# A change to a kernel

A Trainium2 kernel in raw Bass. Each change is traced through the code before it is run; then its result is given, and at the end why.

## The inputs

From the reference program:

~~~python
kernel_name = 'mk_gnn_resnorm_d1_gnn_r8_7d9113'
_drawn_inputs = setup_inputs
def setup_inputs(seed: int=0):
    np.random.seed(seed)
    _w = jnp.asarray
    def _rec_inputs():
        import jax
        import jax.numpy as jnp
        _gk = jax.random.key(seed)
        x = -0.000202 + 1 * jax.random.normal(jax.random.fold_in(_gk, 1), (6250, 128), jnp.float32)
        src = jax.random.randint(jax.random.fold_in(_gk, 2), (100000,), 0, 6250, jnp.int32)
        dst = jax.random.randint(jax.random.fold_in(_gk, 3), (100000,), 0, 6250, jnp.int32)
        _o = jnp.argsort(dst, stable=True)
        src = src[_o]
        dst = dst[_o]
        edge_attr_10 = 0.000254407 + 0.99978 * jax.random.normal(jax.random.fold_in(_gk, 11), (100000, 10), jnp.float32)
        return (x, src, dst, edge_attr_10)
    x, src, dst, edge_attr_10 = _rec_inputs()
    def _L0_gnn_setup():
        import jax, jax.numpy as jnp
        import numpy as np
        N_NODES = 6250
        N_EDGES = 100000
        NODE_DIM = 128
        EDGE_DIM = 10
        IN_DIM = 2 * NODE_DIM + EDGE_DIM
        BN_EPS = 1e-05
        key = jax.random.key(seed)
        ks = jax.random.split(key, 8)
        h = jax.random.normal(ks[0], (N_NODES, NODE_DIM), dtype=jnp.float32)
        edge_index = jax.random.randint(ks[1], (2, N_EDGES), 0, N_NODES, dtype=jnp.int64)
        edge_feat = jax.random.normal(ks[2], (N_EDGES, EDGE_DIM), dtype=jnp.float32)
        scale = 1.0 / np.sqrt(IN_DIM)
        gate_w = jax.random.normal(ks[3], (IN_DIM, NODE_DIM), dtype=jnp.float32) * scale
        gate_b = jax.random.normal(ks[4], (NODE_DIM,), dtype=jnp.float32) * scale
        cand_w = jax.random.normal(ks[5], (IN_DIM, NODE_DIM), dtype=jnp.float32) * scale
        cand_b = jax.random.normal(ks[6], (NODE_DIM,), dtype=jnp.float32) * scale
        bn_gamma = jnp.ones((NODE_DIM,), dtype=jnp.float32)
        bn_beta = jnp.zeros((NODE_DIM,), dtype=jnp.float32)
        return {'h': h, 'edge_index': edge_index, 'edge_feat': edge_feat, 'gate_w': gate_w, 'gate_b': gate_b, 'cand_w': cand_w, 'cand_b': cand_b, 'bn_gamma': bn_gamma, 'bn_beta': bn_beta}
    _L0_gnn_all = _L0_gnn_setup()
    _L0_gnn_in = {k: v for k, v in _L0_gnn_all.items() if k in ('gate_w', 'gate_b', 'cand_w', 'cand_b', 'bn_gamma', 'bn_beta')}
    del _L0_gnn_all
    return {'x': x, 'src': src, 'dst': dst, 'edge_attr_10': edge_attr_10, 'L0_gnn_gate_w': _L0_gnn_in['gate_w'], 'L0_gnn_gate_b': _L0_gnn_in['gate_b'], 'L0_gnn_cand_w': _L0_gnn_in['cand_w'], 'L0_gnn_cand_b': _L0_gnn_in['cand_b'], 'L0_gnn_bn_gamma': _L0_gnn_in['bn_gamma'], 'L0_gnn_bn_beta': _L0_gnn_in['bn_beta']}
def setup_inputs(seed=0):
    import zlib
    import numpy as np
    out = dict(_drawn_inputs(seed))
    spreads = {'L0_gnn_bn_gamma': (1.0, 0.2), 'L0_gnn_bn_beta': (0.0, 0.1)}
    factors = {'L0_gnn_gate_b': 8.0, 'L0_gnn_cand_b': 8.0}
    for name, (base, spread) in spreads.items():
        noise = np.random.default_rng([zlib.crc32(name.encode()), seed]).standard_normal(out[name].shape)
        drawn = base * np.exp(spread * noise) if base else spread * noise
        out[name] = jnp.asarray(drawn.astype(out[name].dtype))
    for name, factor in factors.items():
        out[name] = (out[name] * factor).astype(out[name].dtype)
    return out
~~~

## The kernel

This version passes the check below. Parts that the changes do not touch are left out, as marked.

~~~python
from contextlib import ExitStack
import concourse.bass as bass
from concourse import mybir
P = 128
ALU = mybir.AluOpType
ACT = mybir.ActivationFunctionType
F32 = mybir.dt.float32
BF16 = mybir.dt.bfloat16
I32 = mybir.dt.int32
U32 = mybir.dt.uint32
AX_X = mybir.AxisListType.X
BN_EPS = 1e-5
LN_EPS = 1e-5
def gnn_kernel(nc, x, src, dst, edge_attr, gate_w, gate_b, cand_w, cand_b, gamma, beta, out):
    N, D = x.shape
    E, A = edge_attr.shape
    D2 = 2 * D
    NB = -(-N // P)
    LAST = N - (NB - 1) * P
    assert D == P and NB % 2 == 1 and NB % 7 == 0
    CH = 17
    EP = -(-E // (P * 2 * CH)) * 2 * CH
    TAIL = E - (P - 1) * EP
    assert 0 < TAIL <= EP
    STAGES = EP // CH
    STAGES1 = 8
    COLS = [(0, STAGES1 * CH), (STAGES1 * CH, EP)]
    EARLY = NB - (STAGES - STAGES1)
    assert STAGES % 2 == 0 and STAGES1 % 2 == 0 and EARLY >= 4
    K = 6 * A
    LO = K
    KR = K + 4
    DST = KR // 2 - 1
    REC = KR // 2
    assert 2 * KR == P and N < 1 << 14
    G = 4
    RING = 4
    OHR = 8
    tiles = (E + NB * (P - 1)) // P
    GROUPS = -(-tiles // (G * OHR)) * OHR
    T = GROUPS * G
    ITERS = GROUPS // OHR
    GROWS = G * P
    SPARE = T * P
    assert EP - TAIL <= P
    GH = G.bit_length() - 1
    FILL = 8
    FROWS = T // FILL
    NCH = 7
    CB = NB // NCH
    CW = CB * D
    PE_BLOCKS = 16
    PE_SQUARES = 24
    LN_LAG = 5
    ACT_OUT = 5
    with ExitStack() as ctx:
        def sb(name, shape, dt=F32):
            return ctx.enter_context(nc.sbuf_tensor(name, shape, dt))
        def psum(name, shape, dt=F32):
            return ctx.enter_context(nc.psum_tensor(name, shape, dt))
        def sem(name):
            return ctx.enter_context(nc.semaphore(name))
        records = nc.dram_tensor("records", [SPARE + GROWS * P // G, REC], F32, kind="Internal").ap()
        dst_table = nc.dram_tensor("dst_table", [NB * P, D2], F32, kind="Internal").ap()
        ident = sb("ident", [P, P])
# ... lines 66 to 69 left out
        tile_iota = sb("tile_iota", [NB, T])
        w_src = sb("w_src", [P, D2])
        w_dst = sb("w_dst", [P, D2])
        w_edge = sb("w_edge", [A, D2])
        bias_row = sb("bias_row", [1, D2])
        w_parts = sb("w_parts", [A, 3, D2], BF16)
        w_stack = sb("w_stack", [P, 2, D2], BF16)
        ident_bf = sb("ident_bf", [P, P], BF16)
        minus_ident = sb("minus_ident", [P, P], BF16)
        gamma_row = sb("gamma_row", [1, D2])
        gb = sb("gb", [P, D2])
        ranking = sb("ranking", [P, 7 * EP])
        def rank_buf(k, dt=F32):
            return ranking[:, k * EP:(k + 1) * EP] if dt is F32 else ranking[:, k * EP:(k + 1) * EP].bitcast(dt)
        src_i, dst_i, lo_i, row_i = (rank_buf(k, I32) for k in range(4))
        lo_f, pos, spare = (rank_buf(k) for k in (4, 5, 6))
        hi_f = sb("hi_f", [P, EP], BF16)
        count = sb("count", [P, NB])
        first = sb("first", [P, NB])
        total_f = sb("total_f", [NB, 1])
        total_i = sb("total_i", [NB, 1], I32)
        block_tiles = sb("block_tiles", [NB, 1])
        block_end = sb("block_end", [NB, 1])
        tiles_below = sb("tiles_below", [NB, NB])
        begun = sb("begun", [NB, T])
        tile_block = sb("tile_block", [1, GROUPS, G])
        BITS = (NB - 1).bit_length()
        assert BITS * G <= 24
        packed = sb("packed", [1, GROUPS])
        group_blocks = sb("group_blocks", [1, GROUPS], I32)
        stage = sb("stage", [P, 2, CH, REC])
        stage_bf = stage[:, :, :, :].bitcast(BF16)
        stage_row = sb("stage_row", [P, 2, CH], I32)
        x_in = sb("x_in", [P, RING, D])
        x_t = sb("x_t", [P, 2, D])
        src_parts = sb("src_parts", [P, NB * 3 * D2], BF16)
        dst_out = sb("dst_out", [P, RING, D2])
        shared = sb("shared", [P, EP * A])
        attr = shared[:, :].rearrange("p (t a) -> p t a", a=A)
        rec = sb("rec", [P, RING, G, REC])
        rec_bf = rec[:, :, :, :].bitcast(BF16)
        assert RING * G * D2 + G * P <= 7 * EP
        hot_t = ranking[:, 7 * EP - G * P:].bitcast(BF16).rearrange("p (b n) -> p b n", b=2)
        dst_rows = ranking[:, 0:RING * G * D2].rearrange("p (r j d) -> p r j d", r=RING, j=G)
        hot = sb("hot", [P, OHR, G * P])
        assert FROWS * REC + 2 * D2 <= OHR * G * P
        fill = hot[:, :, :].rearrange("p u n -> p (u n)")[:, 0:FROWS * REC].rearrange("p (r c) -> p r c", c=REC)
        src_rest = hot[:, :, :].rearrange("p u n -> p (u n)")[:, OHR * G * P - 2 * D2:].rearrange("p (b d) -> p b d", b=2)
        attr_t = sb("attr_t", [P, 2, G // 2 * P], BF16)
        GW = G * D2
        z = shared[:, 0:2 * GW].rearrange("p (s w) -> p s w", s=2)
        neg = shared[:, 2 * GW:4 * GW].rearrange("p (s w) -> p s w", s=2)
        parts = shared[:, 4 * GW:6 * GW].rearrange("p (s w) -> p s w", s=2)
        message = shared[:, 6 * GW:7 * GW].rearrange("p (s w) -> p s w", s=2)
# ... lines 124 to 129 left out
        BUF = (0, 1, 0, 1, 0, 1, 2)
# ... lines 131 to 144 left out
        z_ps = psum("z_ps", [P, 2, GW])
# ... lines 146 to 148 left out
        def src_ps(b):
            return z_ps[:, b, 0:D2]
        def dst_ps(b):
            return z_ps[:, b, 512:512 + D2]
        def src_part(nb, k):
            return src_parts[:, bass.ds(nb * (3 * D2) + k * D2, D2)]
        S = {}
        def mk(*names):
            for n in names:
                S[n] = sem(n)
            return [S[n] for n in names]
        (src_loaded, dst_loaded, attr_loaded, weights_loaded, consts_ready, gate_turned) = mk(
            "src_loaded", "dst_loaded", "attr_loaded", "weights_loaded", "consts_ready", "gate_turned")
        (cleared, src_split, counted, rows_ready, base_ps, base_step) = mk(
            "cleared", "src_split", "counted", "rows_ready", "base_ps", "base_step")
        (packing, filled, taken_up, tile_blocks_ready, gb_ps, gb_ready) = mk(
            "packing", "filled", "taken_up", "tile_blocks_ready", "gb_ps", "gb_ready")
        scattered = [sem(f"scattered{i}") for i in range(2)]
        x_loaded = [sem(f"x_loaded{i}") for i in range(RING)]
        dst_stored = [sem(f"dst_stored{i}") for i in range(RING)]
        late_x_loaded = [sem(f"late_x_loaded{i}") for i in range(2)]
        late_dst_stored = [sem(f"late_dst_stored{i}") for i in range(2)]
        (x_turned, x_t_ready, maps_done, src_read, dst_read, rest_ready, middle_ready, low_ready) = mk(
            "x_turned", "x_t_ready", "maps_done", "src_read", "dst_read", "rest_ready", "middle_ready", "low_ready")
        (eq_done, scan_done, placed, idents_ready, w_cleared, w_split, w_stacked, attr_ps_ready, parts_staged) = mk(
            "eq_done", "scan_done", "placed", "idents_ready", "w_cleared", "w_split", "w_stacked", "attr_ps_ready", "parts_staged")
        rec_loaded = [sem(f"rec_loaded{i}") for i in range(RING)]
        gathered = [sem(f"gathered{i}") for i in range(RING)]
        (hot_ready, turned, hot_t_ready, z_done, z_added, logs_ready, parts_ready, gate_ready,
         message_ready, summed, agg_added) = mk(
            "hot_ready", "turned", "hot_t_ready", "z_done", "z_added", "logs_ready", "parts_ready",
            "gate_ready", "message_ready", "summed", "agg_added")
        (xs_loaded, x_beta_ready, part_sum, col_sum, mean_ready, centered, squared, part_sq, sq_sum, var_ready,
         rstd_ready, t_ready, f_abs, f_exp, f_log, softplus_x, y_ready, stats_ready, mv_ready, f_rstd, f_shift, newton_done, node_newton_done, node_product, var_sum, scaled, f_out, act_out,
         out_stored, nstep) = mk(
            "xs_loaded", "x_beta_ready", "part_sum", "col_sum", "mean_ready", "centered", "squared", "part_sq", "sq_sum",
            "var_ready", "rstd_ready", "t_ready", "f_abs", "f_exp", "f_log", "softplus_x", "y_ready", "stats_ready",
            "mv_ready", "f_rstd", "f_shift", "newton_done", "node_newton_done", "node_product", "var_sum", "scaled", "f_out", "act_out", "out_stored", "nstep")
        def newton_step(eng, engine, r, v, q, done, count):
            engine.tensor_tensor(q, v, r, ALU.mult).then_inc(done, 1)
            eng.wait_ge(done, count + 1)
            engine.tensor_tensor(q, q, r, ALU.mult).then_inc(done, 1)
            eng.wait_ge(done, count + 2)
            engine.tensor_scalar(q, q, -0.5, 1.5, ALU.mult, ALU.add).then_inc(done, 1)
            eng.wait_ge(done, count + 3)
            engine.tensor_tensor(r, r, q, ALU.mult).then_inc(done, 1)
            eng.wait_ge(done, count + 4)
        def after(eng, semaphore, value):
            if not isinstance(value, int) or value > 0:
                eng.wait_ge(semaphore, value)
        U = OHR
        def steps(eng, lag, step, count=GROUPS, peeled=1):
            for it in range(peeled):
                for u in range(U):
                    step(it * U, u)
            if peeled < count // U:
                with eng.Fori(peeled, count // U) as it:
                    for u in range(U):
                        step(it * U, u)
            for u in range(count % U + lag):
                step(count - count % U, u)
        def live(base, u, lag, count=GROUPS):
            return not isinstance(base, int) or 0 <= base + u - lag < count
        def fills(base, u, lag, inc):
            return base * (inc // RING) + ((u - lag) // RING + 1) * inc
        def blocks_of(engine, g):
            word = nc.values_load(group_blocks[0:1, bass.ds(g, 1)], engines=(engine,), min_val=0, max_val=(1 << BITS * G) - 1,
                                  skip_runtime_bounds_check_because="each block was capped before they were packed")
            return [((word >> (BITS * j)) & ((1 << BITS) - 1)).with_bounds(min_val=0, max_val=NB - 1) for j in range(G)]
        block = ctx.enter_context(nc.Block())
        @block.sync
        def _(sp):
# ... lines 221 to 223 left out
            def load_block(base, u):
                nb, r = base + u, u % RING
                after(sp, x_turned, nb - RING + 1)
                sp.dma_start(x_in[:, r, :], x[bass.ds(nb * P, P), :]).then_inc(x_loaded[r], 16)
            def store_block(base, u):
                nb, r = base + u - 6, (u - 6) % RING
                sp.wait_ge(dst_read, nb + 1)
                sp.dma_start(dst_table[bass.ds(nb * P, P), :], dst_out[:, r, :]).then_inc(dst_stored[r], 16)
            def blocks_step(base, u):
                if live(base, u, 0, EARLY):
                    load_block(base, u)
                if live(base, u, 6, EARLY):
                    store_block(base, u)
                if base == 0 and u == 5:
                    sp.wait_ge(cleared, 4)
                    sp.dma_start(shared[0:P - 1, :], edge_attr[0:(P - 1) * EP, :].rearrange("(p t) a -> p (t a)", t=EP)).then_inc(attr_loaded, 16)
                    sp.dma_start(shared[P - 1:P, 0:TAIL * A], edge_attr[(P - 1) * EP:E, :].rearrange("(p t) a -> p (t a)", p=1)).then_inc(attr_loaded, 16)
                    sp.dma_start(dst_i[0:P - 1, :], dst[0:(P - 1) * EP].rearrange("(p t) -> p t", t=EP)).then_inc(dst_loaded, 16)
                    sp.dma_start(dst_i[P - 1:P, 0:TAIL], dst[(P - 1) * EP:E].rearrange("(p t) -> p t", p=1)).then_inc(dst_loaded, 16)
# ... lines 243 to 248 left out
            def late_load(i, h, rows=P):
                nb = i * 2 + (EARLY + h)
                sp.wait_ge(x_turned, nb - 1)
                sp.dma_start(x_in[0:rows, h, :], x[bass.ds(nb * P, rows), :]).then_inc(late_x_loaded[h], 16)
            def late_store(i, h):
                nb = i * 2 + (EARLY + h)
                sp.wait_ge(dst_read, nb + 1)
                sp.dma_start(dst_table[bass.ds(nb * P, P), :], dst_out[:, h, :]).then_inc(late_dst_stored[h], 16)
            LATE = (NB - EARLY) // 2
            sp.wait_ge(x_turned, EARLY)
# ... lines 259 to 272 left out
            def load_records(base, u):
                g, r = base + u, u % RING
                after(sp, z_added, g - RING + 1)
                sp.dma_start(rec[:, r, :, :].rearrange("p j c -> p (j c)"),
                             rec_in[bass.ds(g, 1)].rearrange("g p w -> (g p) w")).then_inc(rec_loaded[r], 16)
            steps(sp, 0, load_records)
            sp.wait_ge(z_done, GROUPS)
            sp.dma_start(xs[:, 0:(NB - 1) * D].rearrange("p (b d) -> p b d", d=D),
                         x[0:(NB - 1) * P, :].rearrange("(b p) d -> p b d", p=P)).then_inc(xs_loaded, 16)
# ... lines 282 to 291 left out
        def _(pool):
            pool.iota(node_iota[:, :], pattern=[[1, P]], base=0, channel_multiplier=0,
                      allow_small_or_imprecise_dtypes=True).then_inc(consts_ready, 1)
            pool.iota(tile_iota[:, :], pattern=[[1, T]], base=0, channel_multiplier=0,
                      allow_small_or_imprecise_dtypes=True).then_inc(consts_ready, 1)
            pool.iota(pos[:, :], pattern=[[1, EP]], base=SPARE - TAIL, channel_multiplier=0,
                      allow_small_or_imprecise_dtypes=True).then_inc(consts_ready, 1)
            pool.memset(ones[:, :], 1.0).then_inc(consts_ready, 1)
            pool.memset(stage_bf[:, :, :, LO + 1:LO + 2], 0.0).then_inc(consts_ready, 1)
# ... lines 301 to 318 left out
            def split_table(base, u):
                s = base + u
                if live(base, u, 2, EARLY):
                    pool.wait_ge(src_read, s - 1)
                    pool.tensor_tensor(src_rest[:, u % 2, :], src_rest[:, u % 2, :], src_part(s - 2, 0), ALU.subtract).then_inc(rest_ready, 1)
                if live(base, u, 3, EARLY):
                    pool.wait_ge(middle_ready, s - 2)
                    pool.tensor_tensor(src_part(s - 3, 2), src_rest[:, (u - 3) % 2, :], src_part(s - 3, 1), ALU.subtract).then_inc(low_ready, 1)
# ... lines 327 to 336 left out
            def gather(g, r, it):
                pool.wait_ge(rec_loaded[r], it)
                pool.sem_inc(taken_up, 1)
                for j in range(G):
                    pool.indirect_dma_start(
                        out=dst_rows[:, r, j, :], out_offset=None, in_=dst_table,
                        in_offset=bass.IndirectOffsetOnAxis(ap=rec[:, r, j, DST:DST + 1].bitcast(I32), axis=0),
                    ).then_inc(gathered[r], 16)
            for r in range(RING):
                pool.wait_ge(dst_stored[r], 16 * ((EARLY - r - 1) // RING + 1))
# ... lines 347 to 351 left out
            def chunk(a, c):
                return a[:, c * CW:(c + 1) * CW]
            def node_scales(c):
                nodes = slice(c * CB, (c + 1) * CB)
                pool.wait_ge(mv_ready, 2 * c + 2)
                pool.wait_ge(f_rstd, 2 * c + 2)
                newton_step(pool, nc.gpsimd, node_rstd[:, nodes], node_var[:, nodes], node_newton[:, nodes], node_newton_done, 4 * c)
                pool.tensor_tensor(node_shift[:, nodes], node_mv[:, nodes, 0], node_rstd[:, nodes], ALU.mult).then_inc(node_product, 1)
                pool.wait_ge(node_product, c + 1)
                pool.tensor_scalar(node_shift[:, nodes], node_shift[:, nodes], -1.0, None, ALU.mult).then_inc(f_shift, 1)
            pool.wait_ge(xs_loaded, 32)
            pool.wait_ge(gb_ready, 1)
            for c in range(NCH):
                pool.tensor_tensor(chunk(x_beta, c).rearrange("p (b d) -> p b d", d=D), chunk(xs, c).rearrange("p (b d) -> p b d", d=D),
                                   gb[:, D:D2].unsqueeze(1).to_broadcast([P, CB, D]), ALU.add).then_inc(x_beta_ready, 1)
            for c in range(NCH):
                pool.wait_ge(f_log, c + 1)
                pool.tensor_tensor(chunk(sq, c), chunk(sq, c), chunk(xs, c), ALU.add).then_inc(softplus_x, 1)
                if c >= LN_LAG:
                    node_scales(c - LN_LAG)
# ... lines 372 to 374 left out
        def _(act):
# ... lines 376 to 381 left out
            act.dma_start(gamma_row[:, 0:D], gamma.rearrange("(a d) -> a d", a=1)).then_inc(weights_loaded, 16)
            act.dma_start(gamma_row[:, D:D2], beta.rearrange("(a d) -> a d", a=1)).then_inc(weights_loaded, 16)
            act.wait_ge(weights_loaded, 160)
            for w in (w_src, w_dst, w_edge, bias_row):
                nc.scalar.activation(w[:, 0:D], w[:, 0:D], ACT.Copy, scale=-1.0).then_inc(gate_turned, 1)
            act.wait_ge(cleared, 3)
            rec_fill = records[0:SPARE, :].rearrange("(i p r) c -> i p (r c)", p=P, r=FROWS)
            for i in range(FILL):
                act.dma_start(rec_fill[i], fill[:, :, :].rearrange("p r c -> p (r c)")).then_inc(filled, 16)
            def evacuate(base, u):
                s = base + u
                if live(base, u, 0, EARLY):
                    b = u % 2
                    act.wait_ge(x_turned, s + 1)
                    after(act, maps_done, s - 1)
                    nc.scalar.copy(x_t[:, b, :], sum_ps[:, b, 0:P]).then_inc(x_t_ready, 1)
                if live(base, u, 2, EARLY):
                    nb, b, r = s - 2, u % 2, (u - 2) % RING
                    act.wait_ge(maps_done, s - 1)
                    after(act, low_ready, s - 3)
                    nc.scalar.copy(src_rest[:, b, :], src_ps(b))
                    nc.scalar.copy(src_part(nb, 0), src_ps(b)).then_inc(src_read, 1)
                    if live(base, u, 2 + RING, EARLY + RING):
                        act.wait_ge(dst_stored[r], fills(base, u, 2 + RING, 16))
                    nc.scalar.copy(dst_out[:, r, :], dst_ps(b)).then_inc(dst_read, 1)
                if live(base, u, 3, EARLY):
                    act.wait_ge(rest_ready, s - 2)
                    nc.scalar.copy(src_part(s - 3, 1), src_rest[:, (u - 3) % 2, :]).then_inc(middle_ready, 1)
            steps(act, 3, evacuate, EARLY)
            act.wait_ge(dst_loaded, 32)
# ... lines 412 to 414 left out
                def part(first, copies, value):
                    act.wait_ge(attr_ps_ready, value)
                    nc.scalar.copy(stage_bf[:, h, :, first * A:(first + copies) * A].rearrange("p t (k a) -> p t k a", a=A),
                                   (attr_ps, hot_ps)[h][:, 0:CH * A].rearrange("p (t a) -> p t a", a=A).unsqueeze(2)
                                   .to_broadcast([P, CH, copies, A])).then_inc(parts_staged, 1)
# ... lines 420 to 425 left out
            def late_block(i, h, rows=P):
                nb = i * 2 + (EARLY - STAGES1 + h)
                act.wait_ge(x_turned, nb + 1)
                act.wait_ge(maps_done, nb)
                nc.scalar.copy(x_t[:, h, 0:rows], sum_ps[:, h, 0:rows]).then_inc(x_t_ready, 1)
                act.wait_ge(maps_done, nb + 1)
                act.wait_ge(low_ready, nb)
                nc.scalar.copy(src_rest[:, h, :], src_ps(h))
                nc.scalar.copy(src_part(nb, 0), src_ps(h)).then_inc(src_read, 1)
                after(act, late_dst_stored[h], i * 16 - STAGES1 // 2 * 16)
                nc.scalar.copy(dst_out[:, h, :], dst_ps(h)).then_inc(dst_read, 1)
                act.wait_ge(rest_ready, nb + 1)
                nc.scalar.copy(src_part(nb, 1), src_rest[:, h, :]).then_inc(middle_ready, 1)
            act.wait_ge(rows_ready, 1)
            for k in range(STAGES1):
                stage_columns(k * CH, k % 2, k // 2)
            act.wait_ge(rows_ready, 2)
            for r in range(RING):
                act.wait_ge(dst_stored[r], 16 * ((EARLY - r - 1) // RING + 1))
            def later_stages(i, last=P):
                for h in range(2):
                    stage_columns(i * (2 * CH) + h * CH, h, i)
                    late_block(i, h, last if h else P)
            later_stages(STAGES1 // 2)
            with act.Fori(STAGES1 // 2 + 1, STAGES // 2 - 1) as i:
                later_stages(i)
            later_stages(STAGES // 2 - 1, LAST)
            nc.scalar.preload_act_table_set("natural_log_exp_and_others")
            def step(base, u):
                s = base + u
                b = (u - 1) % 2
                def log_part(n, to, source, function, **scaling):
                    if live(base, u, 3):
                        act.wait_ge(*((logs_ready, s * 3 + (n - 9)) if n else (z_added, s - 2)))
                        nc.scalar.activation(to[:, b, :], source[:, b, :], function, **scaling).then_inc(logs_ready, 1)
                if live(base, u, 3):
                    after(act, parts_ready, s - 4)
                log_part(0, neg, z, ACT.Abs)
                if live(base, u, 1):
                    act.wait_ge(turned, s)
                    after(act, z_done, s - 2)
                    nc.scalar.copy(hot_t[:, b, :], hot_ps[:, :])
                log_part(1, neg, neg, ACT.Exp, scale=-1.0)
                if live(base, u, 1):
                    nc.scalar.copy(attr_t[:, b, :], attr_ps[:, 0:G // 2 * P]).then_inc(hot_t_ready, 1)
                log_part(2, neg, neg, ACT.Ln, bias=1.0)
                if live(base, u, 4):
                    b = (u - 4) % 2
                    act.wait_ge(parts_ready, s - 3)
                    gate = parts[:, b, :].rearrange("p (j d) -> p j d", d=D2)[:, :, 0:D]
                    nc.scalar.activation(gate, gate, ACT.Exp, scale=-1.0).then_inc(gate_ready, 1)
            steps(act, 4, step)
            for c in range(NCH):
                act.wait_ge(centered, c + 1)
                if c == 0:
                    act.wait_ge(col_sum, 1)
                nc.scalar.activation(sq[:, c * CW:(c + 1) * CW], agg[:, c * CW:(c + 1) * CW], ACT.Square).then_inc(squared, 1)
            act.wait_ge(var_ready, 1)
            nc.scalar.activation(rstd[:, :], var, ACT.Ln).then_inc(rstd_ready, 1)
            act.wait_ge(rstd_ready, 1)
            nc.scalar.activation(rstd[:, :], rstd[:, :], ACT.Exp, scale=-0.5).then_inc(rstd_ready, 1)
            act.wait_ge(sq_sum, 1)
            act.wait_ge(part_sq, 1)
            for c in range(NCH + LN_LAG + 1):
                if c < NCH:
                    part = sq[:, c * CW:(c + 1) * CW]
                    act.wait_ge(t_ready, c + 1)
                    nc.scalar.activation(part, agg[:, c * CW:(c + 1) * CW], ACT.Abs).then_inc(f_abs, 1)
                    act.wait_ge(f_abs, c + 1)
                    nc.scalar.activation(part, part, ACT.Exp, scale=-1.0).then_inc(f_exp, 1)
                    act.wait_ge(f_exp, c + 1)
                    nc.scalar.activation(part, part, ACT.Ln, bias=1.0).then_inc(f_log, 1)
                d = c - LN_LAG
                if 0 <= d < NCH:
# ... lines 500 to 502 left out
                    act.wait_ge(f_rstd, 2 * d + 1)
                    nc.scalar.activation(nodes, nodes, ACT.Exp, scale=-0.5).then_inc(f_rstd, 1)
                if 1 <= d:
                    act.wait_ge(f_shift, d)
# ... lines 507 to 512 left out
        def _(dve):
# ... lines 514 to 526 left out
            def count_seven(b0):
                for k in range(7):
                    b = b0 + k
                    after(dve, counted, b - 1 if k else b)
                    v.tensor_scalar(eqb[:, BUF[k], :], hi_f[:, :], node_iota[:, bass.ds(b, 1)], 0.0, ALU.is_equal, ALU.add,
                                    accum_out=count[:, bass.ds(b, 1)]).then_inc(counted, 1)
            count_seven(0)
            with dve.Fori(1, NB // 7) as i:
                count_seven(i * 7)
            v.tensor_scalar(lo_i[:, :], src_i[:, :], P - 1, None, ALU.bitwise_and).then_inc(src_split, 1)
            v.tensor_copy(ident_bf[:, :], ident[:, :]).then_inc(idents_ready, 1)
            v.tensor_scalar(minus_ident[:, :], ident[:, :], -1.0, None, ALU.mult).then_inc(idents_ready, 1)
            dve.wait_ge(src_split, 3)
            v.tensor_copy(lo_f[:, :], lo_i[:, :]).then_inc(src_split, 1)
            dve.wait_ge(base_ps, 1)
            v.tensor_scalar(total_f[:, :], attr_ps[0:NB, NB:NB + 1], float(P - 1), None, ALU.add).then_inc(base_step, 1)
            dve.wait_ge(base_step, 1)
            v.tensor_copy(total_i[:, :], total_f[:, :]).then_inc(base_step, 1)
# ... lines 545 to 550 left out
            dve.wait_ge(base_ps, 2)
            v.tensor_scalar(first[:, :], attr_ps[:, 256:256 + NB], float(P), -1.0, ALU.mult, ALU.add).then_inc(base_step, 1)
            v.tensor_copy(block_end[:, :], attr_ps[0:NB, 256 + NB:257 + NB]).then_inc(base_step, 1)
            dve.wait_ge(base_step, 7)
            v.tensor_tensor(first[:, :], first[:, :], attr_ps[:, 0:NB], ALU.add).then_inc(base_step, 1)
            v.tensor_scalar(begun[:, :], tile_iota[:, :], block_end[:, 0:1], None, ALU.is_ge).then_inc(base_step, 1)
            dve.wait_ge(base_step, 9)
            for n, (t0, t1) in enumerate(COLS):
                w = t1 - t0
                def equal(b, k):
                    v.tensor_scalar(eq[:, k, t0:t1], hi_f[:, t0:t1], node_iota[:, bass.ds(b, 1)], None,
                                    ALU.is_equal).then_inc(eq_done, 1)
                def place_seven(b0):
                    for k in range(7):
                        b, m = b0 + k, BUF[k]
                        dve.wait_ge(eq_done, b + (n * (NB + 1) + 1))
                        v.tensor_tensor_scan(cum[:, m, t0:t1], eq[:, m, t0:t1], eq[:, m, t0:t1], first[:, bass.ds(b, 1)],
                                             ALU.add, ALU.bypass).then_inc(scan_done, 1)
                        after(dve, placed, b + n * NB)
                        equal(b + 1, BUF[(k + 1) % 7])
                        dve.wait_ge(scan_done, b + (n * NB + 1))
                        v.tensor_scalar(first[:, bass.ds(b, 1)], cum[:, m, t1 - 1:t1], 0.0, None, ALU.add)
                        v.copy_predicated(pos[:, t0:t1], eq[:, m, t0:t1], cum[:, m, t0:t1]).then_inc(placed, 1)
# ... lines 574 to 593 left out
                if n == 1:
# ... lines 595 to 599 left out
                    for k, j in enumerate(range(G - 2, -1, -1)):
                        dve.wait_ge(packing, k + 1)
                        v.scalar_tensor_tensor(out=packed[:, :], in0=acc, scalar=float(1 << BITS), in1=tile_block[:, :, j],
                                               op0=ALU.mult, op1=ALU.add).then_inc(packing, 1)
                        acc = packed[:, :]
                    dve.wait_ge(packing, G)
                    v.tensor_copy(group_blocks[:, :], packed[:, :]).then_inc(tile_blocks_ready, 1)
                    dve.wait_ge(gb_ps, 1)
                    v.tensor_copy(gb[:, :], sum_ps[:, 0, 0:D2]).then_inc(gb_ready, 1)
            with dve.Fori(0, (NB - EARLY) // 2) as i:
                for h in range(2):
                    nb = i * 2 + (EARLY + h)
                    dve.wait_ge(src_read, nb + 1)
                    v.tensor_tensor(src_rest[:, h, :], src_rest[:, h, :], src_part(nb, 0), ALU.subtract).then_inc(rest_ready, 1)
                    dve.wait_ge(middle_ready, nb + 1)
                    v.tensor_tensor(src_part(nb, 2), src_rest[:, h, :], src_part(nb, 1), ALU.subtract).then_inc(low_ready, 1)
            def step(base, u):
                s = base + u
                if live(base, u, 7):
                    at = blocks_of(mybir.EngineType.DVE, s - 7)
                def add_sum(j):
                    if live(base, u, 7):
                        if j == 0:
                            dve.wait_ge(summed, s - 6)
                        else:
                            dve.wait_ge(agg_added, (s - 7) * G + j)
                        part = agg[:, bass.ds(at[j] * D, D)]
                        v.tensor_tensor(part, part, sum_ps[:, (u - 7) % 2, j * D:(j + 1) * D], ALU.add).then_inc(agg_added, 1)
                if live(base, u, 3):
                    r, b = (u - 3) % RING, (u - 3) % 2
                    dve.wait_ge(gathered[r], fills(base, u, 3, 16 * G))
                    dve.wait_ge(z_done, s - 2)
                    after(dve, parts_ready, s - 4)
                    v.tensor_tensor(z[:, b, :], z_ps[:, b, :], dst_rows[:, r, :, :].rearrange("p j d -> p (j d)"),
                                    ALU.add).then_inc(z_added, 1)
                if live(base, u, 7):
                    after(dve, agg_added, (s - 7) * G)
                add_sum(0)
                if live(base, u, 0):
                    r = u % RING
                    dve.wait_ge(rec_loaded[r], fills(base, u, 0, 16))
                    after(dve, summed, s - OHR + 1)
                    v.tensor_tensor(hot[:, u, :].rearrange("p (j n) -> p j n", n=P),
                                    node_iota[:, :].unsqueeze(1).to_broadcast([P, G, P]),
                                    rec_bf[:, r, :, LO:LO + 1].to_broadcast([P, G, P]), ALU.is_equal).then_inc(hot_ready, 1)
                add_sum(1)
                if live(base, u, 4):
                    b = (u - 4) % 2
                    dve.wait_ge(logs_ready, s * 3 - 9)
                    after(dve, message_ready, s - 5)
                    v.scalar_tensor_tensor(out=parts[:, b, :], in0=z[:, b, :], scalar=0.0, in1=neg[:, b, :], op0=ALU.max,
                                           op1=ALU.add).then_inc(parts_ready, 1)
                add_sum(2)
                if live(base, u, 5):
                    b = (u - 5) % 2
                    dve.wait_ge(gate_ready, s - 4)
                    after(dve, summed, s - 6)
                    halves = parts[:, b, :].rearrange("p (j d) -> p j d", d=D2)
                    v.tensor_tensor(message[:, b, :].rearrange("p (j d) -> p j d", d=D), halves[:, :, 0:D],
                                    halves[:, :, D:D2], ALU.mult).then_inc(message_ready, 1)
                add_sum(3)
            steps(dve, 7, step)
            def blocks(a, c):
                return a[:, c * CW:(c + 1) * CW].rearrange("p (b d) -> p b d", d=D)
            def over_blocks(a, b0, b1):
                return a[:, b0 * D:b1 * D].rearrange("p (b d) -> p d b", d=D)
            def every_block(a):
                return a.unsqueeze(1).to_broadcast([P, CB, D])
            dve.wait_ge(agg_added, T)
            v.tensor_reduce(rstd[:, :], over_blocks(agg, PE_BLOCKS, NB), AX_X, ALU.add).then_inc(part_sum, 1)
            dve.wait_ge(col_sum, 1)
            v.tensor_reduce(mean[:, :], sum_ps[:, 0, :].rearrange("p (c f) -> p f c", f=D), AX_X, ALU.add).then_inc(mean_ready, 1)
            dve.wait_ge(mean_ready, 1)
            v.tensor_scalar(mean[:, :], mean[:, :], 1.0 / N, None, ALU.mult).then_inc(mean_ready, 1)
# ... lines 674 to 676 left out
            dve.wait_ge(squared, NCH)
            v.tensor_reduce(mean[:, :], over_blocks(sq, PE_SQUARES, NB - 1), AX_X, ALU.add).then_inc(part_sq, 1)
            dve.wait_ge(sq_sum, 1)
            v.tensor_reduce(rstd[:, :], sum_ps[:, 1, :].rearrange("p (c f) -> p f c", f=D), AX_X, ALU.add).then_inc(var_sum, 1)
            dve.wait_ge(var_sum, 1)
            v.tensor_scalar(var, rstd[:, :], 1.0 / N, BN_EPS, ALU.mult, ALU.add).then_inc(var_ready, 1)
            dve.wait_ge(rstd_ready, 2)
            dve.wait_ge(var_ready, 1)
# ... lines 685 to 687 left out
            for c in range(NCH + 1):
# ... lines 689 to 691 left out
                if c > 0:
                    a = blocks(agg, c - 1)
                    dve.wait_ge(scaled, c)
                    dve.wait_ge(x_beta_ready, c)
                    v.tensor_tensor(a, a, blocks(x_beta, c - 1), ALU.add).then_inc(t_ready, 1)
            for c in range(NCH + 2):
                if c < NCH:
                    nodes = slice(c * CB, (c + 1) * CB)
                    dve.wait_ge(softplus_x, c + 1)
                    v.scalar_tensor_tensor(out=blocks(agg, c), in0=blocks(agg, c), scalar=0.0, in1=blocks(sq, c), op0=ALU.max,
                                           op1=ALU.add).then_inc(y_ready, 1)
                    dve.wait_ge(y_ready, c + 1)
                    for b in range(c * CB, (c + 1) * CB):
# ... lines 705 to 710 left out
                    dve.wait_ge(mv_ready, 2 * c + 1)
                    v.tensor_scalar(node_var[:, nodes], node_mv[:, nodes, 1], LN_EPS, None, ALU.add).then_inc(mv_ready, 1)
                if c > 1:
                    d = c - 2
# ... lines 715 to 720 left out
        def _(pe):
            def tables(base, u):
                s = base + u
                if live(base, u, 0, EARLY):
                    r, b = u % RING, u % 2
                    pe.wait_ge(x_loaded[r], fills(base, u, 0, 16))
                    after(pe, x_t_ready, s - 1)
                    pe.transpose(sum_ps[:, b, 0:P], x_in[:, r, :], ident[:, :]).then_inc(x_turned, 1)
                if live(base, u, 1, EARLY):
                    b = (u - 1) % 2
# ... lines 731 to 734 left out
                    pe.matmul(src_ps(b), ones[0:1, :], bias_row[:, :], start=False, stop=True)
                    pe.matmul(dst_ps(b), x_t[:, b, :], w_dst[:, :], start=True, stop=True).then_inc(maps_done, 1)
            def ranks_start():
                pe.wait_ge(counted, NB)
                pe.matmul(attr_ps[:, 0:NB], below[:, :], count[:, :], start=True, stop=True)
                pe.matmul(attr_ps[0:NB, NB:NB + 1], count[:, :], ones[:, 0:1], start=True, stop=True).then_inc(base_ps, 1)
                pe.wait_ge(base_step, 5)
                pe.matmul(attr_ps[:, 256:256 + NB], ones[0:NB, :], tiles_below[:, :], start=True, stop=True)
                pe.matmul(attr_ps[0:NB, 256 + NB:257 + NB], upto[0:NB, 0:NB], block_tiles[:, :], start=True, stop=True).then_inc(base_ps, 1)
            def early_tables(base, u):
                if base == 0 and u == RING:
                    ranks_start()
                tables(base, u)
# ... lines 748 to 770 left out
            def late_tables(i, h, rows=P):
                nb = i * 2 + (EARLY - STAGES1 + h)
                pe.wait_ge(late_x_loaded[h], i * 16 - (STAGES1 // 2 - 1) * 16)
                pe.transpose(sum_ps[:, h, 0:rows], x_in[0:rows, h, :], ident[0:rows, 0:rows]).then_inc(x_turned, 1)
                pe.wait_ge(x_t_ready, nb + 1)
                pe.wait_ge(src_read, nb)
                pe.wait_ge(dst_read, nb)
                pe.matmul(src_ps(h), x_t[:, h, :], w_src[:, :], start=True, stop=False)
                pe.matmul(src_ps(h), ones[0:1, :], bias_row[:, :], start=False, stop=True)
                pe.matmul(dst_ps(h), x_t[:, h, :], w_dst[:, :], start=True, stop=True).then_inc(maps_done, 1)
            pe.wait_ge(idents_ready, 2)
            pe.wait_ge(attr_loaded, 32)
            for k in range(STAGES1):
                split_columns(k % 2, k // 2)
            pe.wait_ge(tile_blocks_ready, 1)
            pe.matmul(sum_ps[:, 0, 0:D2], ones[0:1, :], gamma_row[:, :], start=True, stop=True).then_inc(gb_ps, 1)
            pe.wait_ge(gb_ready, 1)
            def later_stages(i, last=P):
                for h in range(2):
                    split_columns(h, i)
                    late_tables(i, h, last if h else P)
            with pe.Fori(STAGES1 // 2, STAGES // 2 - 1) as i:
                later_stages(i)
            later_stages(STAGES // 2 - 1, LAST)
            pe.wait_ge(low_ready, NB)
            pe.wait_ge(w_stacked, 192)
            def step(base, u):
                s = base + u
                if live(base, u, 2):
                    at = blocks_of(mybir.EngineType.PE, s - 2)
                if live(base, u, 1):
                    pe.wait_ge(hot_ready, s)
                    after(pe, hot_t_ready, s - 1)
                    for j in range(G):
                        pe.transpose(hot_ps[:, j * P:(j + 1) * P], hot[:, (u - 1) % OHR, j * P:(j + 1) * P], ident[:, :])
                    for k in range(G // 2):
                        mm = pe.matmul(attr_ps[:, k * P:(k + 1) * P], rec_bf[:, (u - 1) % RING, 2 * k:2 * k + 2, :].rearrange("p j v -> p (j v)"), ident_bf[:, :],
                                       start=True, stop=True)
                    mm.then_inc(turned, 1)
                if live(base, u, 2):
                    b = (u - 2) % 2
                    pe.wait_ge(hot_t_ready, s - 1)
                    after(pe, z_added, s - 3)
                    for j in range(G):
                        to = z_ps[:, b, j * D2:(j + 1) * D2]
                        pe.matmul(to, attr_t[:, b, j // 2 * P:(j // 2 + 1) * P], w_stack[:, j % 2, :], start=True, stop=False)
                        for k in range(3):
                            mm = pe.matmul(to, hot_t[:, b, j * P:(j + 1) * P],
                                           src_parts[:, bass.ds(at[j] * (3 * D2) + k * D2, D2)], start=False, stop=k == 2)
                    mm.then_inc(z_done, 1)
                if live(base, u, 6):
                    pe.wait_ge(message_ready, s - 5)
                    after(pe, agg_added, (s - 7) * G)
                    o, b = (u - 6) % OHR, (u - 6) % 2
                    for j in range(G):
                        mm = pe.matmul(sum_ps[:, b, j * D:(j + 1) * D], hot[:, o, j * P:(j + 1) * P],
                                       message[:, b, j * D:(j + 1) * D], start=True, stop=True)
                    mm.then_inc(summed, 1)
            steps(pe, 6, step)
            def node_sums(a, blocks, to, chunk_ready=None):
                for c in range(blocks // G):
                    if chunk_ready is not None:
                        pe.wait_ge(chunk_ready, -(-(c + 1) * G // CB))
                    pe.matmul(to, ones[:, :], a[:, c * G * D:(c + 1) * G * D], start=c == 0, stop=False)
            pe.wait_ge(agg_added, T)
            node_sums(agg, PE_BLOCKS, sum_ps[:, 0, :])
            pe.wait_ge(part_sum, 1)
            pe.matmul(sum_ps[:, 0, 0:D], ones[:, :], rstd[:, :], start=False, stop=True).then_inc(col_sum, 1)
            node_sums(sq, PE_SQUARES, sum_ps[:, 1, :], squared)
            pe.wait_ge(squared, NCH)
            pe.matmul(sum_ps[:, 1, 0:D], ones[0:LAST, :], sq[0:LAST, (NB - 1) * D:NB * D], start=False, stop=False)
            pe.wait_ge(part_sq, 1)
            pe.matmul(sum_ps[:, 1, 0:D], ones[:, :], mean[:, :], start=False, stop=True).then_inc(sq_sum, 1)
_INS = ['x', 'src', 'dst', 'edge_attr_10', 'L0_gnn_gate_w', 'L0_gnn_gate_b', 'L0_gnn_cand_w', 'L0_gnn_cand_b',
        'L0_gnn_bn_gamma', 'L0_gnn_bn_beta']
def kernel(**inputs):
# ... lines 847 to 852 left out
    for name in _INS:
        a = _np.ascontiguousarray(inputs[name])
        arrays[f"in_{name}_dram"] = a
        args.append(nc.dram_tensor(f"in_{name}_dram", a.shape, _mybir.dt.from_np(a.dtype), kind="ExternalInput").ap())
    shape = tuple(inputs['x'].shape)
    args.append(nc.dram_tensor("out_0_dram", shape, _mybir.dt.float32, kind="ExternalOutput").ap())
# ... lines 859 to 862 left out
~~~

## The check

Each version is built for the chip and then run in the instruction-level simulator with its race detector on. The run must end, and the outputs must be finite and agree with the reference within bounds. A version can fail by a data race, a semaphore race, a deadlock, NaN or inf, wrong values, a read of memory that it has not written, or a refusal by the build. The simulator fills memory that was never written with NaN and refuses most reads of bytes that still belong to an earlier tile. The race detector takes semaphore waits and drains, with what follows from them, as order. Queue order serves between TensorE's matmuls and transposes, except in the row-tile case below; on another engine it does not order a compute instruction's write after an earlier compute instruction's read, whatever the distance. It also counts as data races, when nothing orders them, two engines on one PSUM bank and 32-partition quadrant, reads included; two matmuls from different row tiles of one tiling mode into one bank and quadrant; and two Pool instructions in which different Q7 cores both read or both write the same 16 partitions, the cores being counted from each operand's start partition. A wait on an engine's compute instruction covers its earlier compute instructions. Most reads of SBUF or PSUM bytes last written under another tensor's name are refused, padding included.

## Change 1, to the kernel above

~~~diff
--- before.py
+++ after.py
@@ -93,6 +93,7 @@
         tiles_below = sb("tiles_below", [NB, NB])
         begun = sb("begun", [NB, T])
         tile_block = sb("tile_block", [1, GROUPS, G])
+        LAST_Z = slice((G - 1) * D2, G * D2)
         BITS = (NB - 1).bit_length()
         assert BITS * G <= 24
         packed = sb("packed", [1, GROUPS])
@@ -174,9 +175,9 @@
             "eq_done", "scan_done", "placed", "idents_ready", "w_cleared", "w_split", "w_stacked", "attr_ps_ready", "parts_staged")
         rec_loaded = [sem(f"rec_loaded{i}") for i in range(RING)]
         gathered = [sem(f"gathered{i}") for i in range(RING)]
-        (hot_ready, turned, hot_t_ready, z_done, z_added, logs_ready, parts_ready, gate_ready,
+        (hot_ready, turned, hot_t_ready, z_done, z_full, last_z_copied, z_added, logs_ready, parts_ready, gate_ready,
          message_ready, summed, agg_added) = mk(
-            "hot_ready", "turned", "hot_t_ready", "z_done", "z_added", "logs_ready", "parts_ready",
+            "hot_ready", "turned", "hot_t_ready", "z_done", "z_full", "last_z_copied", "z_added", "logs_ready", "parts_ready",
             "gate_ready", "message_ready", "summed", "agg_added")
         (xs_loaded, x_beta_ready, part_sum, col_sum, mean_ready, centered, squared, part_sq, sq_sum, var_ready,
          rstd_ready, t_ready, f_abs, f_exp, f_log, softplus_x, y_ready, stats_ready, mv_ready, f_rstd, f_shift, newton_done, node_newton_done, node_product, var_sum, scaled, f_out, act_out,
@@ -460,6 +461,9 @@
                         nc.scalar.activation(to[:, b, :], source[:, b, :], function, **scaling).then_inc(logs_ready, 1)
                 if live(base, u, 3):
                     after(act, parts_ready, s - 4)
+                    act.wait_ge(z_full, s - 2)
+                    nc.scalar.copy(z[:, b, LAST_Z], z_ps[:, b, LAST_Z]).then_inc(last_z_copied, 1)
+                    act.wait_ge(last_z_copied, s - 2)
                 log_part(0, neg, z, ACT.Abs)
                 if live(base, u, 1):
                     act.wait_ge(turned, s)
@@ -628,10 +632,10 @@
                 if live(base, u, 3):
                     r, b = (u - 3) % RING, (u - 3) % 2
                     dve.wait_ge(gathered[r], fills(base, u, 3, 16 * G))
-                    dve.wait_ge(z_done, s - 2)
+                    dve.wait_ge(z_full, s - 2)
                     after(dve, parts_ready, s - 4)
-                    v.tensor_tensor(z[:, b, :], z_ps[:, b, :], dst_rows[:, r, :, :].rearrange("p j d -> p (j d)"),
-                                    ALU.add).then_inc(z_added, 1)
+                    v.tensor_tensor(z[:, b, 0:(G - 1) * D2], z_ps[:, b, 0:(G - 1) * D2],
+                                    dst_rows[:, r, 0:G - 1, :].rearrange("p j d -> p (j d)"), ALU.add).then_inc(z_added, 1)
                 if live(base, u, 7):
                     after(dve, agg_added, (s - 7) * G)
                 add_sum(0)
@@ -807,16 +811,22 @@
                         mm = pe.matmul(attr_ps[:, k * P:(k + 1) * P], rec_bf[:, (u - 1) % RING, 2 * k:2 * k + 2, :].rearrange("p j v -> p (j v)"), ident_bf[:, :],
                                        start=True, stop=True)
                     mm.then_inc(turned, 1)
+                if live(base, u, 3):
+                    b, r = (u - 3) % 2, (u - 3) % RING
+                    pe.wait_ge(gathered[r], fills(base, u, 3, 16 * G))
+                    pe.matmul(z_ps[:, b, LAST_Z], ident[:, :], dst_rows[:, r, G - 1, :], start=False, stop=True).then_inc(z_full, 1)
                 if live(base, u, 2):
                     b = (u - 2) % 2
                     pe.wait_ge(hot_t_ready, s - 1)
                     after(pe, z_added, s - 3)
+                    after(pe, last_z_copied, s - 3)
                     for j in range(G):
                         to = z_ps[:, b, j * D2:(j + 1) * D2]
                         pe.matmul(to, attr_t[:, b, j // 2 * P:(j // 2 + 1) * P], w_stack[:, j % 2, :], start=True, stop=False)
                         for k in range(3):
                             mm = pe.matmul(to, hot_t[:, b, j * P:(j + 1) * P],
-                                           src_parts[:, bass.ds(at[j] * (3 * D2) + k * D2, D2)], start=False, stop=k == 2)
+                                           src_parts[:, bass.ds(at[j] * (3 * D2) + k * D2, D2)], start=False,
+                                           stop=k == 2 and j < G - 1)
                     mm.then_inc(z_done, 1)
                 if live(base, u, 6):
                     pe.wait_ge(message_ready, s - 5)
~~~

### Trace

1. Hunks in order.
- `LAST_Z = slice((G - 1) * D2, G * D2)`: with G = 4 and D2 = 256 this is columns 768:1024.
- Two new semaphores, `z_full` and `last_z_copied`.
- ACT `step`, lag 3: waits on `z_full`, copies `z_ps[:, b, LAST_Z]` to `z[:, b, LAST_Z]`, increments `last_z_copied` and waits on it.
- DVE `step`, lag 3: waits on `z_full` in place of `z_done`; the add shrinks to columns 0:768 of `z_ps`, `z` and to `dst_rows[:, r, 0:3, :]`.
- PE `step`, lag 3: waits on `gathered[r]`, then an fp32 identity matmul adds `dst_rows[:, r, 3, :]` into `z_ps[:, b, LAST_Z]` with `start=False`, incrementing `z_full`.
- PE `step`, lag 2: added wait on `last_z_copied`; `stop` withheld for j = 3.

2. Sizes. tiles = (100000 + 49·127) // 128 = 106223 // 128 = 829; GROUPS = ceil(829/32)·8 = 208; T = 832. GW = 1024. `z_ps` is `[P, 2, GW]` fp32: 4096 bytes per slot, 8192 in all. The Trainium skill, page "PSUM — Partial Sum Buffer", gives a bank as 2 KiB, 512 fp32 columns. The other PSUM tensors are declared in left-out lines 146 to 148; `z_ps` is the first printed. On a bank-aligned start each slot b is two banks: columns 0:512 (j = 0, 1) and columns 512:1024 (j = 2, 3).

3. Slot indices. ACT uses `b = (u - 1) % 2`, which equals `(u - 3) % 2`, the slot used by DVE and by the new PE matmul for group g = s − 3. PE fills group g at s = g + 2 in slot `(u - 2) % 2`; U = 8 is even, so the slot is g % 2 throughout. All three engines address the same slot.

4. `z_full` counts. PE increments once per live lag-3 step: s = 3 gives 1 (g = 0), s = 4 gives 2, s = 103 gives 101, s = 210 gives 208 (g = 207; the tail has base 208, u = 2, inside PE's lag of 6). ACT and DVE wait for `s - 2`: 1, 2, 101, 208. ACT's tail runs u = 0 to 3, and u = 3 gives 208, not live. A single engine increments in order, so every wait is met by exactly one increment.

5. Does the late matmul accumulate correctly? For group g the order in the second bank is: j = 2 with `start=True` (clears the bank's bits, sets 512:768), three adds, j = 3 with `start=True` (clears again, sets 768:1024), three adds. The next PE write to that bank is the identity matmul at step g + 3, placed before that step's lag-2 block, which targets the other slot anyway. The bits on 768:1024 are set, so `ident.T @ dst_rows` is added. Both operands are fp32 in SBUF, 128 by 128 and 128 by 256, and the output lies within one bank. `dst_rows[:, r, 3, :]` is written by the gather, and `pe.wait_ge(gathered[r], fills(base, u, 3, 16 * G))` gives 64 at s = 3 and, at base 8, u = 0, r = 1: 8·16 + (−1 + 1)·64 = 128 for g = 5, the second fill of slot 1. The values hold.

6. Can the waits form a cycle? PE at s = 3 needs the gather of group 0, which needs `rec_loaded[0]`; loads for g = 0 to 3 carry no `z_added` wait. The load of group g needs `z_added` ≥ g − 3, the DVE add of group g − 4, which needs `z_full` of that earlier group only. PE's `after(pe, last_z_copied, s - 3)` at s = 4 needs 1, the ACT copy of group 0 at ACT's s = 3, which needs `z_full` ≥ 1 from PE's s = 3 and `parts_ready` ≥ −1 (skipped). At s = 3 the value 0 is skipped. In PE step s the `z_full` increment comes after the lag-1 wait `hot_t_ready` ≥ s − 1, produced in ACT step s − 1, ahead of ACT's wait in step s. No cycle appears.

7. Reuse of buffers. PE rewrites slot b for group g + 2 at s = g + 4 after `z_added` ≥ g + 1 and `last_z_copied` ≥ g + 1, so both readers of group g are finished. `dst_rows` slot r is regathered after `rec_loaded`, which follows `z_added` ≥ g + 1, which follows `z_full` ≥ g + 1, so PE's read of row 3 precedes the overwrite. ACT's write to `z[:, b, LAST_Z]` follows `after(act, parts_ready, s - 4)`, the DVE read of group g − 2. ACT's Abs reads all of `z[:, b, :]` after `last_z_copied` ≥ s − 2 and `z_added` ≥ s − 2. DVE's later read of `z` follows `logs_ready`. The final `xs` load after `z_done` is unchanged, and the layout of `xs` is left out. These SBUF hazards are closed by the quoted waits.

8. Do ACT and DVE meet in one bank? After `z_full` ≥ s − 2, ACT issues `nc.scalar.copy(z[:, b, LAST_Z], z_ps[:, b, LAST_Z])`, reading columns 768:1024 on all 128 partitions. After the same count DVE issues the add reading `z_ps[:, b, 0:(G - 1) * D2]`, columns 0:768. Columns 512:768 and 768:1024 share the slot's second bank, on all four quadrants. The same PSUM page states that a ScalarE read and a VectorE read on one bank and quadrant collide even at disjoint columns, and the check counts this as a data race.

9. Is there an order between the two reads? At s = 3, ACT's waits before the copy are `parts_ready` (skipped), `z_full` ≥ 1, and earlier `turned` ≥ 2 and `z_done` waits; none follows DVE's add of group 0. The wait `(z_added, s - 2)` sits in `log_part(0, ...)`, after the copy. DVE's waits before the add at s = 3 are `gathered[0]` ≥ 64, `z_full` ≥ 1 and a skipped `parts_ready`; earlier steps wait on `rec_loaded` only. DVE never waits on `last_z_copied`, and its `logs_ready` wait comes later, for the previous group. `z_full` ≥ 1 follows ACT's `hot_t_ready` ≥ 2 from step 2, which precedes the copy and does not cover it. Both reads are released by the same increment with nothing between them. The same holds at s = 103 and s = 210: ACT's `parts_ready` ≥ s − 4 covers only DVE work of step s − 1.

10. Build. Two more semaphores against the 256 on the core, of which some are reserved, no new SBUF or PSUM; the copy reads fp32 PSUM on ScalarE and writes SBUF, which is allowed. Nothing printed points to a refusal.

11. Weighing. Counts, accumulation bits, deadlock and SBUF reuse all close. The unordered ScalarE and VectorE reads of the second bank of `z_ps[:, b, :]` are missing an order on every schedule and arise first at group 0, s = 3. The forecast is a data race reported as a PSUM bank conflict.

Verdict before the run: it fails with a data race (chance of passing: 4 in 100).

### Result

The version failed with a data race.

~~~text
PsumBankConflict: PSUM bank conflict (core 0): Activation READ(z_ps) and the earlier DVE READ(z_ps) both use PSUM bank 1, partitions 0-31, and nothing orders them: the earlier instruction is DVE instruction #562 and engine Activation is only synchronized with DVE instructions through #561.
Prior Instruction I-2118 : DVE TensorTensor wait:S[z_full]>=1 out=[dt.float32@shared_set:[[7820, 128], [1, 768]]] in=[dt.float32@z_ps_set:[[2048, 128], [1, 768]], dt.float32@ranking_set:[[5474, 128], [1, 768]]] op=AluOpType.add  update:S[z_added]++1
Current Instruction I-1131 : ACT TensorCopy wait:S[z_full]>=1 out=[dt.float32@shared_set+768:[[7820, 128], [1, 256]]] in=[dt.float32@z_ps_set+768:[[2048, 128], [1, 256]]]  update:S[last_z_copied]++1
~~~

## Trying a fix

Steps 8 and 9 found this: DVE #562 reads columns 0:768, ACT columns 768:1024, both released by `z_full` ≥ 1 and meeting in bank 1; ACT knows DVE only through #561. ACT needs `z_added` before its copy, the wait `log_part(0, ...)` makes just too late.

~~~diff
--- before.py
+++ after.py
@@ -463,4 +463,5 @@
                     after(act, parts_ready, s - 4)
                     act.wait_ge(z_full, s - 2)
+                    act.wait_ge(z_added, s - 2)
                     nc.scalar.copy(z[:, b, LAST_Z], z_ps[:, b, LAST_Z]).then_inc(last_z_copied, 1)
                     act.wait_ge(last_z_copied, s - 2)
~~~

At s = 3 the copy now follows `z_added` ≥ 1, the completed DVE add of group 0; DVE's read of the slot for group g + 2 already follows `last_z_copied` through PE. The DVE add waits on gathers, `z_full` and older `parts_ready`, never on this copy, so no cycle arises. The remaining risk is a fault hidden until now, such as the late accumulating fp32 matmul with its group held open, or a buffer in a left-out line. Chance of passing: 87 in 100.

The patched version passed the check.

The pass confirms that ACT's copy behind `z_added` ends the conflict and that no further fault shows in the simulator; the patched version was not run on a chip. The patch cures the fault. `act.wait_ge(z_full, s - 2)` stays but adds nothing, since `z_added` follows `z_full`. Given up is the overlap of the copy with the same group's DVE add, its bank 0 columns included. The opposite order, with DVE waiting on `last_z_copied` ≥ s - 2 before its add, would also separate the two reads; it was not run.

## Why change 1 failed

The deciding rule comes from the Trainium skill, page "PSUM — Partial Sum Buffer": two engines on one bank and quadrant collide, read against read and at disjoint columns too. In the kernel before change 1, DVE alone read `z_ps` in this loop. By that page the result on a chip would be harmed when the reads overlap: status 1004 and mostly wrong read data (not run).

The trace in hindsight. Step 8 decided it by placing columns 512:768 and 768:1024 in one bank, and step 9 showed that no wait orders the two reads at s = 3. One detail of step 9 is false: it counts `z_done` waits among those before ACT's copy at s = 3, but `after(act, z_done, s - 2)` has the values -1 and 0 at s = 1 and 2 and is skipped, so of these two only the `turned` waits stand there. The conclusion of step 9 is unaffected.

Step 2 assumed a bank-aligned start for `z_ps` with other PSUM declarations left out; the message names bank 1 for slot 0, which agrees with a start at bank 0. Step 7 left the layout of `xs` unseen. The patched version keeps every hunk of the change and passes, which bears out step 5's accumulation, step 6's freedom from a cycle and step 10's build, in the simulator only. The trace named no second fault, and the run showed none.

To carry over. When a PSUM evacuation is split by columns between ScalarE and VectorE, map each column range to its 512-column fp32 bank. If the ranges share a bank and quadrant, check that waits, directly or through another engine, order one read after the other, since a common wait on the producer leaves them unordered.
